# A change to a kernel

A Trainium2 kernel in Tile. Each change is traced through the code before it is run; then its result is given, and at the end why.

## The inputs

From the reference program:

~~~python
kernel_name = 'mk_gnn_preln_d1_gnn_r8_884bc8'
~~~

The reference program's inputs, by name, type and shape:

~~~text
x: float32 [12500, 128]
src: int32 [400000]
dst: int32 [400000]
edge_attr_32: float32 [400000, 32]
edge_weight1: float32 [400000, 1]
node_vec1: float32 [12500, 1]
L0_gnn_w_src: float32 [128, 128]
L0_gnn_b_src: float32 [128]
L0_gnn_w_dst: float32 [128, 128]
L0_gnn_fc_w1: float32 [32, 64]
L0_gnn_fc_b1: float32 [64]
L0_gnn_fc_w2: float32 [64, 64]
L0_gnn_fc_b2: float32 [64]
L0_gnn_fc_w3: float32 [64, 128]
L0_gnn_fc_b3: float32 [128]
L0_gnn_w_sep: float32 [128, 256]
L0_gnn_b_sep: float32 [256]
L0_gnn_alpha_dot: float32 [1, 8, 16]
L0_gnn_w_proj: float32 [128, 128]
L0_gnn_b_proj: float32 [128]
~~~

## The kernel

This version passes the check below. Parts that the changes do not touch are left out, as marked.

~~~python
from contextlib import ExitStack
import numpy as np
import concourse.bass as bass
import concourse.tile as tile
from concourse import mybir
from concourse.bass import ds
from concourse.masks import make_identity
from concourse._compat import with_exitstack
F32 = mybir.dt.float32
BF16 = mybir.dt.bfloat16
F32R = mybir.dt.float32r
I32 = mybir.dt.int32
# ... lines 13 to 15 left out
PSUM = bass.MemoryType.PSUM
DRAM = bass.MemoryType.DRAM
P = 128
C = 128
H = 8
RAD = 32
BANK = 512
FC = 64
ROW = C + H
RESTART = -(2.0**126)
SKIP = 2.0**20
LN_EPS = 1e-5
RP = 125
TPI = 125
SORT_T = 25
CH = 4
GRP = 16
T = 128
TS = 4
SEC = T * TS
W = 64
PR = 2 * SEC
MP = 8
MQ = 2 * MP
LAG = 12
RAW = 4
AHEAD = 13
# ... lines 43 to 48 stand in the diff
    x, src, dst = a["x"], a["src"], a["dst"]
    ea, ew = a["edge_attr_32"], a["edge_weight1"]
    N, E = x.shape[0], src.shape[0]
    NB = -(-N // P)
    NT = E // P
    RC = E // RP
    NS = -(-E // SEC)
    NP = NS // 2
# ... lines 57 to 59 left out
    dram = ctx.enter_context(tc.tile_pool(name="dram", bufs=1, space=DRAM))
    const = ctx.enter_context(tc.tile_pool(name="const", bufs=1))
    t_src = dram.tile([N, C], F32, name="t_src")
    t_dst = dram.tile([N + W, C], F32, name="t_dst")
    agg = dram.tile([N + W, ROW], F32, name="agg")
    xb = dram.tile([N, C], F32, name="xb")
# ... lines 66 to 72 stand in the diff
    src_s = dram.tile([E, 1], I32, name="src_s")
    ew_s = dram.tile([E, 1], F32, name="ew_s")
# ... lines 75 to 81 stand in the diff
    XG = 14
    groups = [(t, min(t + XG, NF)) for t in range(0, NF, XG)]
    x_v = x[0:NF * P, :].rearrange("(p t) c -> p t c", t=NF)
# ... lines 85 to 91 left out
    ident = const.tile([P, P], F32, name="ident")
# ... lines 93 to 107 left out
    part8 = const.tile([P, 1], F32, name="part8")
    nc.vector.tensor_scalar(part8, part, float(H), None, op0=ALU.mult)
    spread = const.tile([MQ, P], BF16, name="spread")
    below = const.tile([MQ, P], F32, name="below")
    nc.vector.tensor_scalar(below, lane[:MQ, :], part8[:MQ], None, op0=ALU.subtract)
# ... lines 113 to 118 stand in the diff
    def zero(i, z):
        av = agg[0:N, :].rearrange("(p t) c -> p (t c)", p=RP)
        nc.sync.dma_start(out=av[:, i * zc * ROW:(i + 1) * zc * ROW], in_=z)
        if i == 0:
            nc.sync.dma_start(out=agg[N:N + W, :], in_=z[:W, 0:ROW])
    NZ = N // RP // zc
    def mark():
        with tc.tile_pool(name="mark", bufs=1) as mp:
# ... lines 127 to 146 left out
    with tc.tile_pool(name="node", bufs=2) as np_, tc.tile_pool(name="node1", bufs=1) as n1, \
            tc.tile_pool(name="node_ps", bufs=2, space=PSUM) as nps, tc.manual_schedule():
# ... lines 149 to 165 left out
        CC = E // P
# ... lines 167 to 172 left out
        eb = n1.tile([P, NS, 2], I32, name="eb")
# ... lines 174 to 177 left out
        b_n, dot, heads, w1, b1, w2, b2, w3, b3, w_a, b_a, w_v, w_proj, b_out, b_v = wt.values()
        def load_targets():
            nc.sync.dma_start(out=cur[:, 1:CC + 1], in_=dst.rearrange("(p c) -> p c", p=P))
            at = dst[CC - 1:CC]
            with nc.allow_non_contiguous_dma(reason="single targets"):
# ... lines 183 to 191 left out
                nc.sync.dma_start(out=ends[h:NH, 16, :], in_=bass.AP(
                    at.tensor, at.offset, [[1, 1], [E - 1 - (NS - 1) * SEC, 2]]))
                at = dst[SEC:SEC + 1]
                nc.sync.dma_start(out=nexts[0:h], in_=bass.AP(at.tensor, at.offset, [[17 * SEC, h], [SEC, 17]]))
                at = dst[(h * 17 + 1) * SEC:(h * 17 + 1) * SEC + 1]
# ... lines 197 to 203 stand in the diff
        EARLY = (-(-2 * NS // P) - 2) * (P // 2)
        def load_limits():
            with nc.allow_non_contiguous_dma(reason="single targets"):
                at = dst[done(U0) * SEC:done(U0) * SEC + 1]
                nc.sync.dma_start(out=lim[:, 0:UNITS], in_=bass.AP(at.tensor, at.offset, [[1, 1], [8 * SEC, UNITS]]))
# ... lines 209 to 214 stand in the diff
                ap = a[name]
                if name == "b_src":
# ... lines 217 to 259 left out
            pt = nps.tile([P, 4, P], F32, name="pt")
# ... lines 261 to 321 left out
            pt = nps.tile([P, 4, P], F32, name="pt")
# ... lines 323 to 333 left out
        def falls(j):
            s0, s1 = j * CC // 4, (j + 1) * CC // 4
            nc.vector.tensor_tensor(gt[:, s0:s1], cur[:, s0:s1], cur[:, s0 + 1:s1 + 1], op=ALU.is_gt)
        def fits():
# ... lines 338 to 346 left out
            for o in range(0, CC, BANK):
                w = min(BANK, CC - o)
                nc.tensor.matmul(tot[:, :w], ones_b, gt[:, o:o + w], start=(o == 0), stop=False,
                                 skip_group_check=True)
# ... lines 351 to 363 stand in the diff
            nc.vector.tensor_copy(bad, sum_)
            nc.sync.dma_start(out=ends_d[:, 1:2 * NS + 1].rearrange("o (p c) -> (o p) c", p=NH),
                              in_=ends.rearrange("p s i -> p (s i)"))
            none = n1.tile([1, 2], I32, name="none")
# ... lines 368 to 377 left out
        NE = 2 * NS
        NC = -(-NE // P)
# ... lines 380 to 388 left out
        def places():
            on = n1.tile([NC, P], F32, name="on")
            nc.vector.tensor_tensor(on, to[:, 0, :], to[:, 1, :], op=ALU.is_equal)
            nc.vector.scalar_tensor_tensor(on, on, SKIP, to[:, 0, :], op0=ALU.mult, op1=ALU.add)
            pt = nps.tile([P, NC], F32, name="pb", bufs=1)
# ... lines 394 to 400 stand in the diff
        bare = const.tile([P, ROW], F32, name="bare")
        nc.vector.memset(bare, 0.0)
        bvb = n1.tile([C, P], F32, name="bvb")
        def spans():
            nc.vector.tensor_sub(far, eb[:, :, 1], eb[:, :, 0])
            for f in range(2):
                q = slice(f * W, (f + 1) * W)
# ... lines 408 to 416 stand in the diff
            nc.vector.tensor_add(b_out, pv[:, 0, :], b_out)
            nc.tensor.transpose(pv[:, 1, :], bvb, ident)
# ... lines 419 to 425 stand in the diff
        past = n1.tile([1, NX + 1 - E], BF16, name="past")
        def marks(j):
            s_ = slice(j * CC // 4, (j + 1) * CC // 4)
# ... lines 429 to 445 left out
        for i in range(Q):
# ... lines 447 to 472 left out
                raw_scales(i // 4 - 2, i // 4 - 1)
            if i == 19:
# ... lines 475 to 480 stand in the diff
            q = i - (Q - 10)
            products(i, 1)
# ... lines 483 to 490 left out
    def edges(src_r, ew_r, ea_t, key):
        dst_r = dstp[1:E + 1, :].rearrange("(t p) o -> t (p o)", p=P)
        nxt_r = dstp[2:E + 2, :].rearrange("(t p) o -> t (p o)", p=P)
        group = f"scatter_{key}"
        with tc.tile_pool(name=f"idx_{key}", bufs=1) as ip, \
                tc.tile_pool(name=f"ld_{key}", bufs=3) as lp, \
                tc.tile_pool(name=f"gt_{key}", bufs=4) as gp, \
                tc.tile_pool(name=f"sb_{key}", bufs=2) as sp, \
# ... lines 499 to 531 left out
                gs = gp.tile([P, CH, C], F32, name="gs")
# ... lines 533 to 673 left out
    def sort():
# ... lines 675 to 678 left out
        T = SORT_T
        with tc.tile_pool(name="so1", bufs=1) as k1, tc.tile_pool(name="so2", bufs=2) as k2, \
                tc.tile_pool(name="so_ps", bufs=1, space=PSUM) as kp:
# ... lines 682 to 689 left out
            above = k1.tile([P, P], F32, name="above")
# ... lines 691 to 737 left out
            with tc.For_i(0, NT // T, 1, name="place") as it:
# ... lines 739 to 743 left out
                for t in range(T):
                    lo, hi = digits(cols, t)
                    lp = kp.tile([P, P], F32, name="lp")
# ... lines 747 to 751 left out
                    at = k2.tile([P, NB], F32, name="at")
# ... lines 753 to 768 left out
                    for table, row, q in ((ea_s, e_t[:, t, :], 0), (ew_s, cols[:, 4, t:t + 1], 0),
                                          (src_s, ids[:, 1, t:t + 1], 0), (dstp, ids[:, 0, t:t + 1], 1)):
                        nc.gpsimd.indirect_dma_start(
                            out=table[:, :], in_=row, in_offset=None,
                            out_offset=bass.IndirectOffsetOnAxis(ap=pos[:, q:q + 1], axis=0))
    def windows():
# ... lines 775 to 779 left out
        with tc.tile_pool(name="ps", bufs=1, space=PSUM) as pp, \
                tc.manual_schedule(), ExitStack() as held, ExitStack() as work:
            lp = held.enter_context(tc.tile_pool(name="ld", bufs=2, side="right"))
            sp = work.enter_context(tc.tile_pool(name="wk2", bufs=2))
            bank = pp.tile([P, BANK], F32, name="misc")
# ... lines 785 to 792 stand in the diff
                ns = -(-n // TS)
                ri = lp.tile([P, 2, P], I32, name="ri")
                rb = lp.tile([P, 1], I32, name="rb")
# ... lines 796 to 811 left out
                rel[u] = sp.tile([P, T], F32, name="rel")
# ... lines 813 to 837 left out
                w_g[k] = lp.tile([P, PR], F32, name="w_b", bufs=3)
# ... lines 839 to 846 left out
            def split_md(k, i):
                if i == 0:
                    m3[k] = lp.tile([P, 2, C], F32R, name="m3")
                    nc.scalar.copy(m3[k][:, 0, :], md[k])
                else:
                    nc.vector.tensor_sub(m3[k][:, 1, :], md.pop(k), m3[k][:, 0, :])
            def gather(k, f):
# ... lines 854 to 860 stand in the diff
                for t in range(tiles(k, f)):
                    nc.gpsimd.indirect_dma_start(
                        out=gs[:, t, :], out_offset=None, in_=t_src[:, :],
                        in_offset=bass.IndirectOffsetOnAxis(ap=idx[:, t0 + t:t0 + t + 1], axis=0))
                gath[k, f] = gs
            def e_T(k):
                eTs[k] = sp.tile([P, 2 * T], F32, name="eT")
                nc.vector.transpose(eTs[k], e_g.pop(k))
            def mlp1(k):
                p1 = [pp.tile([P, 2 * T], F32, name="m1"), half[:, 0:2 * T]]
# ... lines 871 to 873 left out
                h1s[k] = sp.tile([P, 2, 2 * T], F32, name="h1")
# ... lines 875 to 877 left out
                p2 = pp.tile([P, 2, BANK], F32, name="p3")
# ... lines 879 to 889 left out
                ohT[k] = sp.tile([P, SEC], F32R, name="ohT")
# ... lines 891 to 893 left out
                p3s[k] = pp.tile([C, 2, BANK], F32, name="p3")
# ... lines 895 to 928 left out
            def alphas(k, f):
                pa = pp.tile([C, SEC], F32, name="pa")
# ... lines 931 to 934 left out
                return pa[:, 0:n], sl[:, 0:n]
            def alphas_sum(k, f, pa, sl):
                al = sp.tile([C, SEC], F32, name="al", bufs=6)[:, 0:tiles(k, f) * T]
                nc.vector.scalar_tensor_tensor(al, pa, 0.25, sl, op0=ALU.mult, op1=ALU.add)
# ... lines 939 to 964 stand in the diff
                    S_all[m] = sp.tile([P, SEC], F32, name="S")
                    at = sc_d[m % 2][0]
                    at = bass.AP(at.tensor, at.offset, [[32 * SEC, MQ], [SEC, H], [1, SEC]])
                    nc.sync.dma_start(out=S_all[m], in_=at)
            def load_sm(m):
                sms[m] = sp.tile([MQ, SEC + 1], BF16, name="sm")
                at = same[0:1, m * MQ * SEC:m * MQ * SEC + 1]
# ... lines 972 to 978 stand in the diff
                nc.vector.tensor_tensor_scan(Ms[m][:, 0, :], spread_marks(m, 0), S_all[m], RESTART,
                                             op0=ALU.add, op1=ALU.max)
            def softmax_down(m):
                M = Ms[m]
                nc.vector.tensor_tensor_scan(M[:, 1, ::-1], spread_marks(m, 1)[:, ::-1], M[:, 0, ::-1], RESTART,
                                             op0=ALU.add, op1=ALU.max)
            def softmax_exp(m):
                Ps[m] = sp.tile([P, SEC], F32, name="Pr", bufs=1)
                nc.scalar.activation(Ps[m], Ms[m][:, 0, :], AF.Exp)
            def softmax_sub(m):
# ... lines 989 to 1001 stand in the diff
                t0 = i * (TS // 2)
                for t in range(TS // 2):
                    nc.tensor.transpose(pt[:, t, :], Ps[m][:, (t0 + t) * T:(t0 + t + 1) * T], ident)
# ... lines 1005 to 1015 stand in the diff
                t0 = c % 16 * 8
                nc.vector.tensor_tensor(
                    ohs[c][:, :, 0:W - 1], lane[:T, 0:W - 1].unsqueeze(1).to_broadcast([T, 8, W - 1]),
                    loc[:, t0:t0 + 8].unsqueeze(2).to_broadcast([T, 8, W - 1]), op=ALU.is_equal)
# ... lines 1020 to 1023 left out
            def values(c, f):
                V = pp.tile([T, TS, C], F32, name="V") if c < NP - LAG else \
                    pp.tile([T, TS, C], F32, name=f"pm{f}")
                n = tiles(c, f)
# ... lines 1028 to 1034 stand in the diff
                    Pem[c // MP][:, 0:n, q, :].unsqueeze(3).to_broadcast([T, n, H, C // H]))
            def sums(c):
                acc = half[:, 0:ROW]
                for t in range(TS):
# ... lines 1039 to 1046 left out
                accs[c] = ob
            def store_win(c):
                nc.sync.dma_start(out=win[c * P:(c + 1) * P, :], in_=accs[c])
# ... lines 1050 to 1073 stand in the diff
                nc.vector.tensor_mul(q, q, r[:n].unsqueeze(3).to_broadcast([n, 4, H, C // H]))
            def unit_turn(u, pool, bank):
                n, g = unit_rows(u)[2], gu.pop(u)
# ... lines 1077 to 1083 stand in the diff
                py = pp.tile([P, 4, C], F32, name=bank)
                for t in range(4):
                    nc.tensor.matmul(py[:n, t, :], qT[:, t, :n], w_proj, start=True, stop=True)
                pys[u] = py
            def unit_out(u):
                n0, n1, n = unit_rows(u)
                y = xs.pop(u)
                nc.vector.tensor_add(y[:n], pys.pop(u)[:n], y[:n])
                nc.sync.dma_start(out=out[n0:n1, :].rearrange("(p t) c -> p t c", t=4), in_=y[:n])
            LAST_M = (NP - 1) // MP
# ... lines 1094 to 1097 left out
            def width(g):
                return min(P, NE - g * P)
# ... lines 1100 to 1103 left out
                nodes[g] = sp.tile([P, P + 2], I32, name="node", bufs=2)
                nc.sync.dma_start(out=nodes[g][:, 0:w + 2], in_=ends_d[0:1, e0:e0 + w + 2].to_broadcast([P, w + 2]))
            def block_load(g):
                w, e0 = width(g), g * P
                if g not in nodes:
                    block_nodes(g)
# ... lines 1110 to 1116 stand in the diff
                rrs[g] = sp.tile([P, ROW], F32, name="rr", bufs=1)
                for i in range(2):
                    nc.sync.dma_start(out=rrs[g][i * q:(i + 1) * q, :], in_=rows_w[s:s + q, i * (W - 1), :])
            def block_maxima(g):
                w, node = width(g), nodes.pop(g)
# ... lines 1122 to 1132 left out
            def block_factors(g):
                w, up, mx = width(g), ups[g], mxs[g][:, 0:width(g)]
                de = des[g] = sp.tile([P, P], F32, name="de", bufs=2)[:, 0:w]
                nc.vector.tensor_add(de, up[:, 0:w], cuts.pop(g)[:, 0:w])
                nc.vector.tensor_sub(de, de, up[:, 1:1 + w])
                nc.vector.tensor_sub(mx, mx, up[:, 1:1 + w])
            def block_exp(g):
                nc.scalar.activation(des[g], des[g], AF.Exp)
                mx = mxs[g][:, 0:width(g)]
                nc.scalar.activation(mx, mx, AF.Exp)
            def block_columns(g):
                w, rr = width(g), rrs.pop(g)
                rx = sp.tile([P, C], F32, name="rx", bufs=1)
                nc.scalar.copy(rx[:w].rearrange("p (h k) -> p h k", h=H),
                               rr[:w, C:ROW].unsqueeze(2).to_broadcast([w, H, C // H]))
                pt = small()
                nc.tensor.transpose(pt[:, 0, 0:w], rr[:w, 0:C], ident[:w, :w])
                nc.tensor.transpose(pt[:, 1, 0:w], rx[:w, :], ident[:w, :w])
                mx = mxs.pop(g)
                nc.vector.tensor_mul(mx[:, 1:w:2], mx[:, 1:w:2], differ.pop(g)[:, 1:w:2])
                tots[g] = [sp.tile([P, P], F32, name=n, bufs=2) for n in ("rn", "rd")]
                for k, r in enumerate(tots[g]):
                    nc.vector.tensor_mul(r[:, 0:w].rearrange("p (s i) -> p i s", i=2),
                                         pt[:, k, 0:w].rearrange("p (i s) -> p i s", i=2),
                                         mx[:, 0:w].rearrange("p (s i) -> p i s", i=2))
            def block_totals(g):
                w, de = width(g), des.pop(g)
                for k, r in enumerate(tots[g]):
                    nc.vector.tensor_tensor_scan(r[:, 0:w], de, r[:, 0:w],
                                                 tots[g - 1][k][:, P - 1:P] if g else 0.0, op0=ALU.mult, op1=ALU.add)
            def block_quotients(g):
                w = width(g)
                qe[g] = sp.tile([P, P], F32, name="qe", bufs=1)
                q = qe[g][:, 0:w]
                nc.vector.tensor_scalar(q, tots[g][1][:, 0:w], 1e-16, None, op0=ALU.add)
                nc.vector.reciprocal(q, q)
                nc.vector.tensor_mul(q, q, tots[g][0][:, 0:w])
            def block_rows_out(g, ob):
                w = width(g)
                po = small().rearrange("p k q -> p (k q)")
                nc.tensor.matmul(po[:w, 0:C], qe.pop(g)[:, 0:w], w_proj, start=True, stop=True)
                nc.vector.tensor_add(ob[:w, :], po[:w, 0:C], b_out[:w])
            def block_out(g):
                ob = sp.tile([P, C], F32, name="obk", bufs=1)
                block_rows_out(g, ob)
                nc.sync.dma_start(out=obs_d[g * P:(g + 1) * P, :], in_=ob)
# ... lines 1179 to 1185 stand in the diff
                tc.add_to_no_dep_group("combined", st.ins)
# ... lines 1187 to 1198 stand in the diff
            def has(k):
                return 0 <= k < NP
# ... lines 1201 to 1204 left out
                load_w(k)
            def step(k):
# ... lines 1207 to 1213 stand in the diff
                    prep_load(0)
                if has(k + 2) and k >= 0:
                    load_w(k + 2)
                if has(k + 4) and k + 4 >= 2:
                    load_md(k + 4)
                if k % 2 and k >= -1 and has(k + 3):
# ... lines 1220 to 1226 stand in the diff
                if k == 4:
                    prep_make(0)
                if k % 16 == 7 and has(k + 9):
# ... lines 1230 to 1247 left out
                if has(k):
                    sources(k, 0)
                if has(k + 2):
# ... lines 1251 to 1256 stand in the diff
                    alphas_sum(k - 1, 0, *sl)
                if has(k + 2):
# ... lines 1259 to 1273 left out
                if has(c - 1):
                    sums(c - 1)
                    if k >= NP:
                        if k == NP + LAG:
# ... lines 1278 to 1285 stand in the diff
                    scores(k - 2)
                if k == NP:
# ... lines 1288 to 1303 left out
                if has(k - 1) and k < NP:
                    alphas_sum(k - 1, 1, *sl)
                if k == NP:
                    nc.scalar.activation(warm, eps[0:1, :], AF.Exp)
# ... lines 1308 to 1313 stand in the diff
                    softmax_T(m - 1, 0)
                if has(k + 1):
                    mlp2(k + 1)
                if has(k - MP):
# ... lines 1318 to 1324 left out
            last = NC - 1
            for k in range(-5, NP):
                step(k)
                if k == NP - 4:
                    block_load(last - 1)
                if k == NP - 2:
                    block_maxima(last - 1)
# ... lines 1332 to 1348 stand in the diff
                for i in range(2):
                    nc.sync.dma_start(out=rrs[last][i * q:(i + 1) * q - 2, :],
                                      in_=rows_w[s:s + q - 2, i * (W - 1), :])
            def last_rows_2():
                q = width(last) // 2
                for i in range(2):
# ... lines 1355 to 1371 stand in the diff
            for k in range(NP, NP + LAG + 1):
# ... lines 1373 to 1393 stand in the diff
    def load_xb(x_fin):
        for t0, t1 in groups:
# ... lines 1396 to 1399 left out
    def final(fp, x_fin, turned, product):
        ends_q = [1, 3] + list(range(6, Q, 3)) + [Q]
        parts = [(quads[a][0], quads[b - 1][1]) for a, b in zip([0] + ends_q, ends_q)]
        at = [next(j for j, (t0, t1) in enumerate(parts) if t0 <= q0 < t1) for q0, _ in quads]
        gs, qTs = {}, {}
        def load_g(j):
            t0, t1 = parts[j]
            gs[j] = fp.tile([P, t1 - t0, ROW], F32, name=f"g{j}", bufs=1)
# ... lines 1408 to 1430 left out
            qTs[i] = fp.tile([P, 4, P], F32, name="qT")
# ... lines 1432 to 1445 left out
        made = 0
# ... lines 1447 to 1457 left out
    with fit.Else():
        with tc.tile_pool(name="none", bufs=1) as op:
# ... lines 1460 to 1468 left out
        with tc.tile_pool(name="bias", bufs=1) as op:
            bias = op.tile([RP, C], F32, name="bias")
# ... lines 1471 to 1484 left out
        with tc.tile_pool(name="fin_b", bufs=3) as fp, tc.tile_pool(name="fin1_b", bufs=1) as f1, \
                tc.tile_pool(name="fin_ps", bufs=2, space=PSUM) as fps, tc.manual_schedule():
# ... lines 1487 to 1489 left out
            final(fp, x_fin, lambda i: fps.tile([P, 4, P], F32, name="pt"),
                  lambda i: fps.tile([P, 4, C], F32, name="py"))
# ... lines 1492 to 1522 left out
~~~

## The check

Each version is built for the chip and then run in the instruction-level simulator with its race detector on. The run must end, and the outputs must be finite and agree with the reference within bounds. A version can fail by a data race, a semaphore race, a deadlock, NaN or inf, wrong values, a read of memory that it has not written, or a refusal by the build. The simulator fills memory that was never written with NaN and refuses most reads of bytes that still belong to an earlier tile. Tile gives a tile its slot at its first write; tiles of one tag take their slots in the order in which the code first writes them, while other ready work may be reordered; a deadlock over slots is found when the kernel is built.

## Change 1, to the kernel above

~~~diff
--- before.py
+++ after.py
@@ -43,6 +43,8 @@
 UNIT = 512
 UNITS = 23
 U0 = 306
+DIRECT = 13
+GSB = 5
 @with_exitstack
 def gnn_kernel(ctx: ExitStack, tc: tile.TileContext, a: dict, out: bass.AP):
     nc = tc.nc
@@ -66,7 +68,8 @@
     win = dram.tile([NS * W, ROW], F32, name="win")
     obs_d = dram.tile([2 * NS, C], F32, name="obs_d")
     ends_d = dram.tile([1, 2 * NS + 2], I32, name="ends_d")
-    max_d = dram.tile([H, 2 * NS], F32, name="max_d")
+    MW = 2 * MQ * -(-NP // MP)
+    max_d = dram.tile([H, MW], F32, name="max_d")
     sc_d = [dram.tile([MP // 2, P, SEC], F32, name=f"sc_d{i}") for i in range(2)]
     dstp = dram.tile([E + 2, 1], I32, name="dstp")
     same = dram.tile([1, NX + 1], BF16, name="same")
@@ -75,7 +78,9 @@
     ea_s = dram.tile([E, RAD], F32, name="ea_s")
     def done(k):
         return 2 * (k - LAG - 2) + 2
-    assert done(U0 + 4 * (UNITS - 1)) < NS and UNITS * UNIT + P * 4 >= N - UNIT
+    D = NP - DIRECT
+    IN_AGG = done(U0 + 4 * (UNITS - 1)) // 2
+    assert D < IN_AGG and done(U0 + 4 * (UNITS - 1)) < NS and UNITS * UNIT + P * 4 >= N - UNIT
     NF = N // P
     tail = N - NF * P
     assert NB == NF + 1
@@ -113,6 +118,9 @@
     above = const.tile([MQ, P], F32, name="above")
     nc.vector.tensor_scalar(above, below, 0.0, None, op0=ALU.is_ge)
     nc.vector.scalar_tensor_tensor(spread, below, float(H), above, op0=ALU.is_lt, op1=ALU.mult)
+    spread4 = const.tile([MQ, P], BF16, name="spread4")
+    nc.vector.tensor_copy(spread4.rearrange("i (j b h) -> i j b h", j=4, b=4),
+                          spread.rearrange("i (b j h) -> i j b h", b=4, j=4))
     zc = 5
     assert N % RP == 0 and N // RP % zc == 0
     base = const.tile([1, 2, NP], I32, name="base")
@@ -197,7 +205,7 @@
                 nc.sync.dma_start(out=nexts[h:NH, 0:16], in_=bass.AP(at.tensor, at.offset, [[1, 1], [SEC, 16]]))
         nexts = n1.tile([NH, 17], I32, name="nexts")
         nc.vector.memset(nexts, 0)
-        lim = n1.tile([1, UNITS + 2], I32, name="lim")
+        lim = n1.tile([1, UNITS + 3], I32, name="lim")
         thr = n1.tile([1, UNITS], F32, name="thr")
         nc.gpsimd.iota(thr, pattern=[[UNIT, UNITS]], base=UNIT, channel_multiplier=0,
                        allow_small_or_imprecise_dtypes=True)
@@ -209,6 +217,7 @@
                 nc.sync.dma_start(out=lim[:, UNITS:UNITS + 1], in_=dst[EARLY * SEC:EARLY * SEC + 1].unsqueeze(0))
                 nc.sync.dma_start(out=lim[:, UNITS + 1:UNITS + 2],
                                   in_=dst[(NS - 1) * SEC:(NS - 1) * SEC + 1].unsqueeze(0))
+                nc.sync.dma_start(out=lim[:, UNITS + 2:UNITS + 3], in_=dst[2 * D * SEC:2 * D * SEC + 1].unsqueeze(0))
         def weights_list():
             pairs = []
             for name, t in wt.items():
@@ -351,13 +360,15 @@
             nc.tensor.matmul(tot[:, 0:1], cnt, ones[:, 0:1], start=False, stop=True, skip_group_check=True)
             sum_ = n1.tile([1, 1], F32, name="sum_")
             nc.vector.tensor_reduce(sum_, tot, AX.X, ALU.add)
-            miss = n1.tile([1, UNITS + 3], F32, name="miss")
+            miss = n1.tile([1, UNITS + 4], F32, name="miss")
             nc.vector.tensor_tensor(miss[:, 0:UNITS], lim[:, 0:UNITS], thr, op=ALU.is_lt)
             nc.vector.tensor_scalar(miss[:, UNITS:UNITS + 1], lim[:, UNITS:UNITS + 1], float(UNITS * UNIT), None,
                                     op0=ALU.is_ge)
             nc.vector.tensor_scalar(miss[:, UNITS + 1:UNITS + 2], lim[:, UNITS + 1:UNITS + 2], float(N - W + 1), None,
                                     op0=ALU.is_lt)
             nc.vector.tensor_copy(miss[:, UNITS + 2:UNITS + 3], ends[0:1, 0, 0:1])
+            nc.vector.tensor_scalar(miss[:, UNITS + 3:UNITS + 4], lim[:, UNITS + 2:UNITS + 3], float(UNITS * UNIT),
+                                    None, op0=ALU.is_gt)
             more_ = n1.tile([1, 1], F32, name="more_")
             nc.vector.tensor_reduce(more_, miss, AX.X, ALU.add)
             nc.vector.tensor_add(sum_, sum_, more_)
@@ -394,7 +405,10 @@
             nc.tensor.transpose(pt, on, ident[:NC, :NC])
             nc.vector.tensor_copy(ids, pt)
         w_score = const.tile([C, C], F32, name="w_score")
-        w_s = const.tile([C, 32], F32, name="w_s")
+        w_s4 = const.tile([C, 4, 32], F32, name="w_s4")
+        w_s = w_s4[:, 0, :]
+        w_all = n1.tile([C, 32], F32, name="w_all")
+        ids_d = const.tile([P, DIRECT], I32, name="ids_d")
         b_s = const.tile([P, 1], F32, name="b_s")
         tgt = const.tile([P, NP], F32, name="tgt")
         far = const.tile([P, NS], BF16, name="far")
@@ -408,9 +422,27 @@
                 nc.vector.tensor_scalar(tgt[q, :], eb[q, f::2, 0], part[q, :], float(f * W),
                                         op0=ALU.add, op1=ALU.subtract)
             nc.vector.tensor_scalar(w_score, heads, dot, 0.8, op0=ALU.mult, op1=ALU.mult)
-            nc.vector.memset(w_s, 0.0)
-            nc.vector.tensor_copy(w_s[:, 0:H], w_score[:, 0:C:C // H])
+            nc.vector.memset(w_s4, 0.0)
+            for b in range(4):
+                nc.vector.tensor_copy(w_s4[:, b, b * H:(b + 1) * H], w_score[:, 0:C:C // H])
+                nc.vector.tensor_copy(w_all[:, b * H:(b + 1) * H], w_score[:, 0:C:C // H])
             nc.vector.tensor_copy(bvb, b_v.to_broadcast([C, P]))
+        def direct_ids():
+            nodes_d = n1.tile([P, 3, DIRECT], F32, name="nodes_d")
+            hide = n1.tile([P, DIRECT], F32, name="hide")
+            nc.vector.memset(nodes_d, SKIP)
+            for f in range(2):
+                q = slice(f * W, (f + 1) * W)
+                for e, s0, i in ((0, 2 * D + f, 0), (1, 2 * D + f, 1), (2, 2 * D + f + 1, 0)):
+                    n = len(range(s0, NS, 2))
+                    nc.vector.tensor_copy(nodes_d[q, e, 0:n], eb[q, s0::2, i])
+            t = tgt[:, D:NP]
+            nc.vector.tensor_tensor(hide, t, nodes_d[:, 2, :], op=ALU.is_ge)
+            for e in range(2):
+                nc.vector.tensor_tensor(nodes_d[:, e, :], t, nodes_d[:, e, :], op=ALU.is_equal)
+                nc.vector.tensor_add(hide, hide, nodes_d[:, e, :])
+            nc.vector.scalar_tensor_tensor(hide, hide, SKIP, t, op0=ALU.mult, op1=ALU.add)
+            nc.vector.tensor_copy(ids_d, hide)
         def cuts():
             pv = nps.tile([P, 4, P], F32, name="pt")
             nc.tensor.matmul(pv[:, 0, :], bvb, w_proj, start=True, stop=True)
@@ -419,7 +451,7 @@
             nc.vector.tensor_scalar(bare[:, 0:C], pv[:, 1, :], -1e-16, None, op0=ALU.mult)
             pb = nps.tile([P, 1], F32, name="pb", bufs=1)
             for j in range(4):
-                nc.tensor.matmul(pb[32 * j:32 * j + 32, :], w_s, b_a, start=True, stop=True)
+                nc.tensor.matmul(pb[32 * j:32 * j + 32, :], w_all, b_a, start=True, stop=True)
             nc.vector.tensor_scalar(b_s, pb, 0.25, None, op0=ALU.mult)
             places()
         sm = n1.tile([P, CC], BF16, name="sm")
@@ -475,6 +507,8 @@
                 spans()
             if i == 21:
                 cuts()
+            if i == 22:
+                direct_ids()
         for t in range(Q, 4 * RQ):
             raw_gather(t)
         for i in range(Q - 10, Q):
@@ -785,8 +819,9 @@
             warm = sp.tile([1, 1], F32, name="warm", bufs=1)
             half = bank[:, 0:BANK // 2]
             prep, d_g, w_g, md, gath = {}, {}, {}, {}, {}
-            eTs, h1s, h2s, ohT, m3, mTs, als, S_all, sms, Ps, Pem, pvx, ohs, accs, xs, Ms, pms, p3s, rads, rel, locs, made, gu, qTs, pys = (
-                {} for _ in range(25))
+            dqs, eTs, h1s, h2s, ohT, m3, mTs, als, S_all, sms, Ps, Pem, pvx, ohs, accs, xs, Ms, pms, p3s, rads, rel, locs, made, gu, qTs, pys = (
+                {} for _ in range(26))
+            ready, late_out = [], []
             def prep_load(u):
                 t0 = u * P
                 n = min(P, NT - t0)
@@ -854,7 +889,7 @@
                 if k < RAW:
                     return
                 gs = early[k][:, f * SEC:(f + 1) * SEC].rearrange("p (t c) -> p t c", c=C) if k < AHEAD else \
-                    lp.tile([P, TS, C], F32, name=f"gs{f}", bufs=5)
+                    lp.tile([P, TS, C], F32, name=f"gs{f}", bufs=GSB)
                 u = k // 16
                 idx = prep[u]
                 t0 = (k % 16 * 2 + f) * TS
@@ -939,26 +974,26 @@
                 als[2 * k + f] = al
             def scores(k):
                 ps = pp.tile([P, SEC], F32, name="m1")
+                m, b = k // MP, k % MP // 2
                 js = range(4 if has(k) else 2)
                 ns = [tiles(k - 1 + j // 2, j % 2) * T for j in js]
                 for j in js:
-                    nc.tensor.matmul(ps[32 * j:32 * j + 32, 0:ns[j]], w_s, als.pop(2 * k - 2 + j),
-                                     start=True, stop=True)
-                Sp = sp.tile([P, SEC], F32, name="Sp")
-                m, b = k // MP, k % MP // 2
+                    nc.tensor.matmul(ps[32 * j:32 * j + 32, 0:ns[j]], w_s4[:, b if m == LAST_M else 0, :],
+                                     als.pop(2 * k - 2 + j), start=True, stop=True)
                 if m == LAST_M:
                     if b == 0:
                         S_all[m] = sp.tile([P, SEC], F32, name="S")
-                        nc.vector.memset(S_all[m], 0.0)
-                    for j0 in range(0, len(ns), 2):
-                        for n0, n1, j1 in ((0, ns[j0 + 1], j0 + 2), (ns[j0 + 1], ns[j0], j0 + 1)):
-                            if n0 < n1:
-                                q = slice(32 * j0, 32 * j1)
-                                nc.scalar.activation(Sp[q, n0:n1], ps[q, n0:n1], AF.Identity, bias=b_s[q], scale=1.0)
+                        nc.scalar.activation(S_all[m], ps, AF.Identity, bias=b_s, scale=1.0)
+                        return
+                    S = S_all[m]
+                    if min(ns) == SEC:
+                        nc.vector.tensor_add(S, ps, S)
+                        return
                     for j in js:
-                        q = 32 * b + H * j
-                        nc.scalar.dma_start(out=S_all[m][q:q + H, 0:ns[j]], in_=Sp[32 * j:32 * j + H, 0:ns[j]])
+                        q = slice(32 * j, 32 * j + 32)
+                        nc.vector.tensor_add(S[q, 0:ns[j]], ps[q, 0:ns[j]], S[q, 0:ns[j]])
                     return
+                Sp = sp.tile([P, SEC], F32, name="Sp", bufs=1)
                 nc.scalar.activation(Sp, ps, AF.Identity, bias=b_s, scale=1.0)
                 nc.sync.dma_start(out=sc_d[m % 2][b], in_=Sp)
                 if b == MP // 2 - 1:
@@ -972,7 +1007,7 @@
                 nc.sync.dma_start(out=sms[m], in_=bass.AP(at.tensor, at.offset, [[SEC, MQ], [1, SEC + 1]]))
             def spread_marks(m, o):
                 pt = pp.tile([P, SEC], F32, name="m1")
-                nc.tensor.matmul(pt, spread, sms[m][:, o:o + SEC], start=True, stop=True)
+                nc.tensor.matmul(pt, spread4 if m == LAST_M else spread, sms[m][:, o:o + SEC], start=True, stop=True)
                 return pt
             def softmax_up(m):
                 Ms[m] = sp.tile([P, 2, SEC], F32, name="M", bufs=1)
@@ -989,13 +1024,27 @@
                 M = Ms[m]
                 nc.vector.tensor_sub(M[:, 0, :], S_all[m], M[:, 1, :])
                 with nc.allow_non_contiguous_dma(reason="the maxima at the sections' ends"):
-                    n = min(MQ, NS - m * MQ)
-                    whole = MQ if n == MQ else n - 1
-                    for e, q0, q1, o in ((0, 0, n, 0), (1, 0, whole, SEC - 1),
-                                         (1, whole, n, E - 1 - (NS - 1) * SEC)):
+                    if m == LAST_M:
+                        at = max_d[0:1, 0:1]
+                        n = NS - m * MQ - 1
+                        j, b = n % 4, n // 4
+                        parts = [(0, 0, 4, 4, 0)]
+                        parts += [(1, j0, j1, nb, SEC - 1) for j0, j1, nb in ((0, j, 4), (j, j + 1, b), (j + 1, 4, 4))
+                                  if j1 > j0]
+                        for e, j0, j1, nb, o in parts:
+                            nc.sync.dma_start(
+                                out=bass.AP(at.tensor, at.offset + (m * MQ + j0) * 2 + e,
+                                            [[2, j1 - j0], [8, nb], [MW, H], [1, 1]]),
+                                in_=M[32 * j0:32 * (j1 - 1) + nb * H, 1, o:o + 1])
+                        q = 32 * j + b * H
+                        nc.sync.dma_start(
+                            out=bass.AP(at.tensor, at.offset + (m * MQ + n) * 2 + 1, [[MW, H], [1, 1]]),
+                            in_=M[q:q + H, 1, E - 1 - (NS - 1) * SEC:E - (NS - 1) * SEC])
+                        return
+                    for e, q0, q1, o in ((0, 0, MQ, 0), (1, 0, MQ, SEC - 1)):
                         if q1 > q0:
                             at = max_d[0:1, (m * MQ + q0) * 2 + e:(m * MQ + q0) * 2 + e + 1]
-                            at = bass.AP(at.tensor, at.offset, [[2, q1 - q0], [2 * NS, H], [1, 1]])
+                            at = bass.AP(at.tensor, at.offset, [[2, q1 - q0], [MW, H], [1, 1]])
                             nc.sync.dma_start(out=at, in_=M[q0 * H:q1 * H, 1, o:o + 1])
             def softmax_T(m, i):
                 pt = half[:T, :].rearrange("p (t q) -> p t q", t=TS // 2)
@@ -1005,11 +1054,13 @@
                 if i == 0:
                     Pem[m] = sp.tile([T, TS, MQ, H], F32, name="Pem")
                 nc.scalar.copy(Pem[m][:, t0:t0 + TS // 2].rearrange("p t q h -> p t (q h)"), pt)
+            def place_of(c, f):
+                q = c % MP * 2 + f
+                return q if c // MP < LAST_M else 4 * (q % 4) + q // 4
             def weights(c):
                 pvx[c] = sp.tile([T, 2, TS, ROW], F32, name="pvx")
-                q = c % MP * 2
                 for f in range(2):
-                    nc.scalar.copy(pvx[c][:, f, :, C:ROW], Pem[c // MP][:, :, q + f, :])
+                    nc.scalar.copy(pvx[c][:, f, :, C:ROW], Pem[c // MP][:, :, place_of(c, f), :])
             def one_hot(c):
                 loc = locs[c // 16]
                 ohs[c] = sp.tile([T, 8, W], F32, name="oh", bufs=2)
@@ -1028,7 +1079,7 @@
                 for t in range(n):
                     o = f * SEC + t * T
                     nc.tensor.matmul(V[:, t, :], mTs[c][:, o:o + T], w_v, start=True, stop=True)
-                q = c % MP * 2 + f
+                q = place_of(c, f)
                 nc.vector.tensor_mul(
                     pvx[c][:, f, 0:n, 0:C].rearrange("p t (h k) -> p t h k", h=H),
                     V[:, 0:n, :].rearrange("p t (h k) -> p t h k", h=H),
@@ -1050,24 +1101,55 @@
             def store(c, f):
                 at = nc.sync.value_load(base[0:1, f, c:c + 1])
                 nc.sync.dma_start(out=agg[ds(at, W - 1), :], in_=accs[c][f * W:(f + 1) * W - 1, :])
+            def direct_quotients(c):
+                o = accs[c]
+                rd = sp.tile([P, H], F32, name="dr")
+                nc.vector.tensor_scalar(rd, o[:, C:ROW], 1e-16, None, op0=ALU.add)
+                nc.vector.reciprocal(rd, rd)
+                dqs[c] = sp.tile([P, C], F32, name="dq")
+                nc.vector.tensor_mul(dqs[c].rearrange("p (h k) -> p h k", h=H),
+                                     o[:, 0:C].rearrange("p (h k) -> p h k", h=H),
+                                     rd.unsqueeze(2).to_broadcast([P, H, C // H]))
+            def direct_turn(c):
+                pys[c] = pp.tile([P, SEC], F32, name="m1")
+                nc.tensor.transpose(pys[c][:, 0:P], dqs.pop(c), ident)
+                qTs[c] = sp.tile([P, C], F32, name="dT")
+                nc.scalar.copy(qTs[c], pys[c][:, 0:P])
+            def direct_out(c):
+                py = pys.pop(c)[:, P:2 * P]
+                nc.tensor.matmul(py, qTs.pop(c), w_proj, start=True, stop=True)
+                y = xw_at(c)
+                nc.vector.tensor_add(y, py, y)
+                ready.append(c)
+                if late_out:
+                    direct_scatter()
+            def direct_scatter():
+                for c in ready:
+                    st = nc.gpsimd.indirect_dma_start(
+                        out=out[:, :], in_=xw_at(c), in_offset=None,
+                        out_offset=bass.IndirectOffsetOnAxis(ap=ids_d[:, c - D:c - D + 1], axis=0),
+                        bounds_check=N - 1, oob_is_err=False)
+                    tc.declare_no_dep(st.ins, group="combined", reason="each node's row is written once")
+                    tc.add_to_no_dep_group("combined", st.ins)
+                ready.clear()
             def unit_rows(u):
                 n0, n1 = u * UNIT, min((u + 1) * UNIT, N)
                 assert (n1 - n0) % 4 == 0
                 return n0, n1, (n1 - n0) // 4
             def load_unit(u, pool):
                 n0, n1, n = unit_rows(u)
-                gu[u] = pool.tile([P, 4, ROW], F32, name="gu", bufs=1 if u < UNITS else 2)
-                (nc.gpsimd if u == UNITS - 1 else nc.sync).dma_start(out=gu[u][:n], in_=agg[n0:n1, :].rearrange("(p t) c -> p t c", t=4))
+                gu[u] = pool.tile([P, 4, ROW], F32, name="gu", bufs=1)
+                nc.sync.dma_start(out=gu[u][:n], in_=agg[n0:n1, :].rearrange("(p t) c -> p t c", t=4))
             def load_x(u, pool):
                 n0, n1, n = unit_rows(u)
-                xs[u] = pool.tile([P, 4, C], F32, name="xs", bufs=1 if u < UNITS else 2)
-                (nc.gpsimd if u >= UNITS - 1 else nc.sync).dma_start(out=xs[u][:n], in_=x[n0:n1, :].rearrange("(p t) c -> p t c", t=4))
+                xs[u] = pool.tile([P, 4, C], F32, name="xs", bufs=1)
+                (nc.scalar if u == UNITS - 1 else nc.sync).dma_start(out=xs[u][:n], in_=x[n0:n1, :].rearrange("(p t) c -> p t c", t=4))
             def unit_bias(u):
                 n = unit_rows(u)[2]
                 nc.vector.tensor_add(xs[u][:n], xs[u][:n], b_out[:n].unsqueeze(1).to_broadcast([n, 4, C]))
             def unit_quotients(u, pool):
                 n, g = unit_rows(u)[2], gu[u]
-                r = pool.tile([P, 4, H], F32, name="ru", bufs=1 if u < UNITS else 2)
+                r = pool.tile([P, 4, H], F32, name="ru", bufs=1)
                 nc.vector.tensor_scalar(r[:n], g[:n, :, C:ROW], 1e-16, None, op0=ALU.add)
                 nc.vector.reciprocal(r[:n], r[:n])
                 q = g[:n, :, 0:C].rearrange("p t (h k) -> p t h k", h=H)
@@ -1077,7 +1159,7 @@
                 pt = pp.tile([P, 4, P], F32, name=bank)
                 for t in range(4):
                     nc.tensor.transpose(pt[:, t, :n], g[:n, t, 0:C], ident[:n, :n])
-                qTs[u] = pool.tile([P, 4, P], F32, name="qT", bufs=1 if u < UNITS else 2)
+                qTs[u] = pool.tile([P, 4, P], F32, name="qT", bufs=1)
                 nc.scalar.copy(qTs[u][:, :, :n], pt[:, :, :n])
             def unit_product(u, bank):
                 n, qT = unit_rows(u)[2], qTs.pop(u)
@@ -1110,7 +1192,7 @@
                 mxs[g] = sp.tile([P, P], F32, name="mx", bufs=2)
                 at = max_d[0:1, e0:e0 + 1]
                 nc.sync.dma_start(out=mxs[g][:, 0:w], in_=bass.AP(
-                    at.tensor, at.offset, [[NE, H], [0, C // H], [1, w]]))
+                    at.tensor, at.offset, [[MW, H], [0, C // H], [1, w]]))
             def block_rows(g):
                 q = width(g) // 2
                 s = g * (P // 2)
@@ -1179,7 +1261,7 @@
             def scatter(g):
                 w = width(g)
                 st = nc.gpsimd.indirect_dma_start(
-                    out=out[:, :], in_=ye[:w, g, :], in_offset=None,
+                    out=out[:, :], in_=ye_at(g)[:w, :], in_offset=None,
                     out_offset=bass.IndirectOffsetOnAxis(ap=ids[:w, g:g + 1], axis=0),
                     bounds_check=N - 1, oob_is_err=False)
                 tc.declare_no_dep(st.ins, group="combined", reason="each node's row is written once")
@@ -1187,12 +1269,21 @@
             def rows_x(g):
                 w = width(g)
                 nc.gpsimd.indirect_dma_start(
-                    out=xe[:w, g, :], out_offset=None, in_=x[:, :],
+                    out=xe_at(g)[:w, :], out_offset=None, in_=x[:, :],
                     in_offset=bass.IndirectOffsetOnAxis(ap=ids[:w, g:g + 1], axis=0),
                     bounds_check=N - 1, oob_is_err=False)
-            def add_rows(g0, g1):
-                w = width(g1 - 1)
-                nc.vector.tensor_add(ye[:w, g0:g1, :], ye[:w, g0:g1, :], xe[:w, g0:g1, :])
+            def rows_dx(c):
+                nc.gpsimd.indirect_dma_start(
+                    out=xw_at(c), out_offset=None, in_=x[:, :],
+                    in_offset=bass.IndirectOffsetOnAxis(ap=ids_d[:, c - D:c - D + 1], axis=0),
+                    bounds_check=N - 1, oob_is_err=False)
+            big = {}
+            def xw_at(c):
+                return big["xw", (c - D) // TS][:, (c - D) % TS, :]
+            def xe_at(g):
+                return big["xe", g // TS][:, g % TS, :]
+            def ye_at(g):
+                return big["ye", g // 8][:, g % 8 * C:(g % 8 + 1) * C]
             stages = {0: lambda g: (block_load(g), block_rows(g)), 2: block_maxima, 4: block_factors,
                       6: block_columns, 7: block_totals, 8: block_quotients, 9: block_out}
             assert LAST_M * MP == (NC - 1) * SB and NP - LAST_M * MP < MP and LATE + (NC - 3) * SB + 9 < NP and (LATE + 5) % MP == 3
@@ -1207,7 +1298,8 @@
                 c = k - LAG
                 if has(c - 2) and k <= NP:
                     store_win(c - 2)
-                    store(c - 2, 0)
+                    if c - 2 < IN_AGG:
+                        store(c - 2, 0)
                 if k % 16 == 4 and has(k + 12):
                     prep_load((k + 12) // 16)
                 if k == 2:
@@ -1220,7 +1312,7 @@
                     load_d((k + 3) // 2)
                 if has(k) and k % MP == 4:
                     load_sm(k // MP)
-                if has(c - 2) and k <= NP:
+                if has(c - 2) and k <= NP and c - 2 < IN_AGG:
                     store(c - 2, 1)
                 if k % 16 == 8 and has(k + 8):
                     prep_turn((k + 8) // 16)
@@ -1251,6 +1343,8 @@
                     gather(k + 2, 0)
                 if unit and q == 2:
                     unit_turn(u, sp, "m1")
+                if c - 2 >= D and has(c - 2):
+                    direct_turn(c - 2)
                 if has(k + 1):
                     split_md(k + 1, 1)
                 if has(k - 1):
@@ -1278,8 +1372,11 @@
                             last_rows_2()
                         else:
                             store_win(c - 1)
-                        store(c - 1, 0)
-                        store(c - 1, 1)
+                        if c - 1 < IN_AGG:
+                            store(c - 1, 0)
+                            store(c - 1, 1)
+                    if c - 1 >= D:
+                        direct_quotients(c - 1)
                 if has(c):
                     one_hot(c)
                 if 0 <= k - 2 < NP - 1 and k % 2 == 1:
@@ -1308,6 +1405,11 @@
                 if unit and q == 2:
                     unit_product(u, "m1")
                     unit_out(u)
+                    if u == UNITS - 1:
+                        late_out.append(u)
+                        direct_scatter()
+                if c - 2 >= D and has(c - 2):
+                    direct_out(c - 2)
                 if has(k):
                     message(k)
                 if has(k - MP) and r == 3:
@@ -1332,17 +1434,30 @@
                     block_nodes(last)
                 if k == NP - 1:
                     block_factors(last - 1)
-            held.close()
-            tail_pool = held.enter_context(tc.tile_pool(name="fin1", bufs=1, side="right"))
-            ye = tail_pool.tile([P, NC, C], F32, name="ye")
-            xe = tail_pool.tile([P, NC, C], F32, name="xe")
-            rest = range(UNITS, -(-N // UNIT))
-            nc.gpsimd.dma_start(out=ye[:, 0:last - 1, :],
-                                in_=obs_d[0:(last - 1) * P, :].rearrange("(g p) c -> p g c", p=P))
-            for u in rest:
-                load_x(u, tail_pool)
+            for i in range(-(-DIRECT // TS)):
+                big["xw", i] = lp.tile([P, TS, C], F32, name="gs0", bufs=GSB)
+            for i in range(-(-NC // TS)):
+                big["xe", i] = lp.tile([P, TS, C], F32, name="gs1", bufs=GSB)
+            for i in range(2):
+                big["ye", i] = lp.tile([P, PR], F32, name="w_b", bufs=3)
+            for c in range(D, NP):
+                rows_dx(c)
+            g0 = min(8, last - 1)
+            nc.gpsimd.dma_start(out=big["ye", 0][:, 0:g0 * C].rearrange("p (g c) -> p g c", c=C),
+                                in_=obs_d[0:g0 * P, :].rearrange("(g p) c -> p g c", p=P))
+            nc.gpsimd.dma_start(out=big["ye", 1][:, 0:(last - 1 - g0) * C].rearrange("p (g c) -> p g c", c=C),
+                                in_=obs_d[g0 * P:(last - 1) * P, :].rearrange("(g p) c -> p g c", p=P))
+            for i in range(-(-DIRECT // TS)):
+                n = min(TS, DIRECT - i * TS)
+                nc.gpsimd.tensor_tensor(big["xw", i][:, 0:n, :], big["xw", i][:, 0:n, :],
+                                        b_out.unsqueeze(1).to_broadcast([P, n, C]), op=ALU.add)
             for g in range(NC):
                 rows_x(g)
+            def sum_rows():
+                for g in range(0, last - 1, TS):
+                    n = min(TS, last - 1 - g)
+                    v = big["ye", g // 8][:, g % 8 * C:(g % 8 + n) * C].rearrange("p (g c) -> p g c", c=C)
+                    nc.gpsimd.tensor_tensor(v, v, big["xe", g // TS][:, 0:n, :], op=ALU.add)
             def last_rows():
                 q, s = width(last) // 2, last * (P // 2)
                 rrs[last] = sp.tile([P, ROW], F32, name="rr", bufs=1)
@@ -1355,17 +1470,18 @@
                     nc.scalar.dma_start(out=rrs[last][(i + 1) * q - 2:(i + 1) * q, :],
                                       in_=accs[NP - 1][i * (W - 1):i * (W - 1) + W + 1:W, :])
             def rows_end(g):
-                block_rows_out(g, ye[:, g, :])
-                add_rows(g, g + 1)
+                w, y = width(g), ye_at(g)
+                block_rows_out(g, y)
+                nc.vector.tensor_add(y[:w, :], y[:w, :], xe_at(g)[:w, :])
             jobs = {
                 3: lambda: block_exp(last - 1),
                 4: lambda: block_load(last),
                 6: lambda: (block_maxima(last), block_rows(last - 1)),
-                7: lambda: (block_columns(last - 1), block_factors(last)),
-                8: lambda: (block_totals(last - 1), block_quotients(last - 1), block_exp(last),
-                            add_rows(0, last - 1), [scatter(g) for g in range(last - 1)]),
-                9: lambda: rows_end(last - 1),
-                10: lambda: [unit_bias(u) for u in rest],
+                7: lambda: (sum_rows(), [scatter(g) for g in range(last - 1)]),
+                8: lambda: (block_factors(last), block_exp(last)),
+                9: lambda: block_columns(last - 1),
+                10: lambda: (block_totals(last - 1), block_quotients(last - 1)),
+                LAG: lambda: (rows_end(last - 1), scatter(last - 1)),
                 LAG - 1: last_rows,
             }
             assert SB * (NC - 1) + LAG + 1 == NP + 6
@@ -1373,21 +1489,13 @@
                 step(k)
                 if k - NP in jobs:
                     jobs[k - NP]()
-            for u in rest:
-                load_unit(u, tail_pool)
+            direct_turn(NP - 1)
+            direct_out(NP - 1)
             block_columns(last)
-            for u in rest:
-                unit_quotients(u, tail_pool)
-            for u, t in zip(rest, ("pm0", "pm1")):
-                unit_turn(u, tail_pool, t)
             block_totals(last)
             block_quotients(last)
-            for u, t in zip(rest, ("V", "pa")):
-                unit_product(u, t)
-                unit_out(u)
             rows_end(last)
-            for g in range(last - 1, NC):
-                scatter(g)
+            scatter(last)
             work.close()
     out_v = out[0:NF * P, :].rearrange("(p t) c -> p t c", t=NF)
     agg_v = agg[0:NF * P, :].rearrange("(p t) c -> p t c", t=NF)
~~~

### Trace

1. The diff, in order.
   - New constants `DIRECT = 13` and `GSB = 5`.
   - `max_d` is widened to `MW`. `D` and `IN_AGG` are added, with an assert.
   - `spread4` is the permuted head map. `lim` and `miss` each grow by one column.
   - `w_s4`, `w_all`, `ids_d` and `direct_ids` are new.
   - `scores` for `LAST_M` now accumulates into `S`. The maxima stores are rewritten, and `place_of` is added.
   - `direct_quotients`, `direct_turn` (PSUM tag `m1`), `direct_out` and `direct_scatter` are new.
   - The unit pools go to `bufs=1`, and some DMAs change engine.
   - `xe`, `ye` and `xw` move into slots of `gs0`, `gs1` and `w_b`. The tail units are removed.
   - `step` gains direct calls, and the jobs are reordered.

2. Sizes. The asserts bound N by 12800, and N must be a multiple of 625. `SB * (NC - 1) + LAG + 1 == NP + 6` and the other asserts are met by E = 400000. That gives NS = 782, NP = 391, NE = 1564, NC = 13 and LAST_M = 48 (384 = 48·8, so SB = 32). Hence D = 378, `done(394)` = 762 and IN_AGG = 381. The assert `D < IN_AGG` holds. MW = 2·16·49 = 1568, at least NE.

3. Is the permuted layout consistent? Normal row: 8(4b+j)+h. Last group: 32j+8b+h. `w_s4[:, b, b*H:(b+1)*H]` puts the heads of batch b at columns 8b, and j selects the 32-row quadrant. The `spread4` rearrangement maps (b j h) to (j b h). `place_of` gives 4·(q%4)+q//4, so q = 5 maps to 4·1+1 = 5 and q = 6 to 9. These agree with 32j+8b. Bias goes in once, at b = 0, over all 128 rows; `w_all` fills every batch's eight rows, so `b_s` is right in all of them. This closes.

4. Are the maxima written to the right places? n = 782−768−1 = 13, so j = 1 and b = 3. The e = 0 part writes 16 sections, up to column 1566, inside MW. For e = 1 the parts are (0,1,4), (1,2,3) and (2,4,4). For j = 1 there are three blocks, sections 1, 5 and 9, and section 13 is written apart from row 32+24 = 56. The readers use `[MW, H]`. Closed by the stride match.

5. Who writes `S` beyond the short section? `S_all[m]` gets a full-width activation at b = 0, where all four matmuls are of width 512. Later batches add only `0:ns[j]`, and the rest keeps finite values. Each vector add has one PSUM input and one SBUF input, which is legal.

6. Which nodes go out twice? Unit 22 writes nodes up to 11775. The windows from 378 scatter into `out` as well. `direct_scatter` is first called after `unit_out(22)`, when `late_out` is filled. Only the scatters join the no-dependency group in the printed lines, so a scatter still waits for the unit's write. The new `miss` term requires `dst[2*D*SEC]` to be at most 11776, so every later node lies in a direct window.

7. Slots of the moved buffers. `xw` takes 4 of 5 `gs0` slots, `xe` 4 of 5 `gs1` slots, `ye` 2 of 3 `w_b` slots. `ye` 0 holds groups 0 to 7 in 1024 floats, and `ye` 1 holds groups 8 to 12 in 640. The gathers and weight loads for window 390 come at step 388, before these allocations. Rows with a `SKIP` id are not written by `rows_dx`, yet the GpSimd add reads them; their results are dropped by the scatter's bounds check. Whether the simulator objects to that read is not settled by the printed lines. The replaced `xe` was filled by the same kind of bounded gather.

8. PSUM tag `m1`. The pool is `tc.tile_pool(name="ps", bufs=1, space=PSUM)`. Tags: `misc` 1 bank, `m1` 1, `p3` 2, `V` 1, `pa` 1, `pm0` 1, `pm1` 1: eight banks, which the Trainium skill's PSUM page gives as the whole memory. So `m1` has exactly one slot.

9. How long does a direct tile hold it? `direct_turn` writes `pys[c][:, 0:P]` by a transpose. `direct_out` later pops the same tile, writes `[:, P:2*P]` by matmul, and reads it in `tensor_add(y, py, y)`. The slot is free only after that add.

10. Does any `m1` tile get its first write between the two calls? In `step` the printed order is:
    - `if unit and q == 2: unit_turn(u, sp, "m1")`
    - `if c - 2 >= D and has(c - 2): direct_turn(c - 2)`
    - further on, `if unit and q == 2: unit_product(u, "m1")` and `unit_out(u)`
    - only then `direct_out(c - 2)`.

    `unit_product` creates `pp.tile([P, 4, C], F32, name=bank)` with bank `m1`, inside the interval.

11. Do both conditions hold in one step? Direct calls run for k−14 ≥ 378, so from k = 392 to 403. Unit 22 needs `done(394)` = 762 sections. Stores of window k−14 happen at step k, and window 380 is stored at k = 394. The load therefore belongs to step 394 = U0+4·22 or later, and its q == 2 step follows, by this spacing k = 396. The exact definitions of `unit` and `q` are left out, but a correct unit 22 cannot reach its turn before 394. At k = 396 the direct window is 382, inside 378..390.

12. Steps at k = 396 by hand. `unit_turn(22)` takes `m1`, the ScalarE copy reads it, and it is released. `direct_turn(382)` takes `m1` with its transpose. `unit_product(22)` issues four matmuls into a new `m1` tile, and these need window 382's tile released. That release needs the add in `direct_out(382)`, which needs the matmul into columns 128..255, placed on TensorE after the four. Could it be moved ahead? The block is under `tc.manual_schedule()`, and the product's tile is first written before it in the code. The Trainium skill states that matmuls run in program order. The cycle is: product matmul → release of `pys[382]` → direct add → direct matmul → product matmul.

13. Earlier trips: at k = 392 no unit product is at q == 2 under the 4-step spacing from 306 (392−306 = 86, q = 2). That is wrong: 86 mod 4 = 2, so unit 21 has its q == 2 step at 392, with window 378 direct. The same cycle therefore already appears there. At k = 391 no direct call runs. After the loop, `direct_turn(390)` and `direct_out(390)` are adjacent and close.

14. Weighing: the layout, maxima and double-write questions close; the skipped rows remain a lesser doubt. The one-slot `m1` cycle at k = 392, and again at k = 396, does not depend on timing and is met while the schedule is being built. The forecast is a deadlock over the `m1` slot.

Verdict before the run: it deadlocks (chance of passing: 7 in 100).

### Result

The version deadlocked.

~~~text
DeadlockException: Deadlock detected!
Tile m1_54359 (needed by I-54360, InstMatmult from kernel.py::1168) is waiting for a slot of tag 'm1' (without tag= or offset=, a tile's tag is its name) of pool 'ps' (bufs=1); all of that tag's slots are held by m1_54324.
If the tiles on a line above must be live at the same time, raise bufs= for their tag or give some of them another tag.
  line 1628, in kernel: with tile.TileContext(nc) as tc:
~~~

## Trying a fix

Steps 9 to 13 found it. Counted from the hunk header, line 1168 is the matmul in `unit_product`: it needs `m1_54359`, while `m1_54324`, by that order window 378's `pys` tile, holds the one slot. Turn and product need separate, short-lived tiles.

~~~diff
--- before.py
+++ after.py
@@ -1112,10 +1112,10 @@
                                      rd.unsqueeze(2).to_broadcast([P, H, C // H]))
             def direct_turn(c):
-                pys[c] = pp.tile([P, SEC], F32, name="m1")
-                nc.tensor.transpose(pys[c][:, 0:P], dqs.pop(c), ident)
+                pt = pp.tile([P, SEC], F32, name="m1")
+                nc.tensor.transpose(pt[:, 0:P], dqs.pop(c), ident)
                 qTs[c] = sp.tile([P, C], F32, name="dT")
-                nc.scalar.copy(qTs[c], pys[c][:, 0:P])
+                nc.scalar.copy(qTs[c], pt[:, 0:P])
             def direct_out(c):
-                py = pys.pop(c)[:, P:2 * P]
+                py = pp.tile([P, SEC], F32, name="m1")[:, 0:P]
                 nc.tensor.matmul(py, qTs.pop(c), w_proj, start=True, stop=True)
                 y = xw_at(c)
~~~

The turn's tile is now released by the ScalarE copy into `dT`, and the product's tile by the add in `direct_out`, so neither spans another `m1` first write, left-out ones likely included. The bank count stays at eight and SBUF is unchanged. The risk is a second fault that the deadlock hid: the slots taken for `xw`, `xe` and `ye`, the bounded gathers' skipped rows, or the reordered jobs. None of these shows a definite fault. Chance of passing: 79 in 100.

The patched version was refused by the build.

~~~text
ValueError: Unable to balance aps with more than 3 dims for APs max_d_67 and M_54407 with shapes [4, 4, 8, 1] and [128, 1, 1, 1]; aps [[2, 4], [8, 4], [1568, 8], [1, 1]] and [[1024, 128], [1, 1], [1, 1], [1, 1]]
  Generated at kernel.py:1035
  line 1628, in kernel: with tile.TileContext(nc) as tc:
~~~

### A second try, on top of the first

The run reports no deadlock over `m1` any more; a fault that the first one hid now shows. At line 1035 the DMA from `M_54407` into `max_d_67` pairs a source of 128 partitions, one element each, with an output pattern of four dimensions, `[[2, 4], [8, 4], [1568, 8], [1, 1]]`. That is the `e = 0` entry of the new `parts` in `softmax_sub`: four `j`, four `b`, eight heads and the element. The build does not balance more than three. The `e = 1` entry `(j + 1, 4, 4)` spans `j` 2 and 3 and has the same form. A repair must drop the `j` dimension. Rows of one `j` are contiguous from `32 * j`, so one DMA per `j` needs only `[[8, nb], [MW, H], [1, 1]]`, the form of the normal group's accepted store.

~~~diff
--- before.py
+++ after.py
@@ -1029,12 +1029,11 @@
                         n = NS - m * MQ - 1
                         j, b = n % 4, n // 4
-                        parts = [(0, 0, 4, 4, 0)]
-                        parts += [(1, j0, j1, nb, SEC - 1) for j0, j1, nb in ((0, j, 4), (j, j + 1, b), (j + 1, 4, 4))
-                                  if j1 > j0]
-                        for e, j0, j1, nb, o in parts:
+                        parts = [(0, j0, 4, 0) for j0 in range(4)]
+                        parts += [(1, j0, b if j0 == j else 4, SEC - 1) for j0 in range(4)]
+                        for e, j0, nb, o in parts:
                             nc.sync.dma_start(
                                 out=bass.AP(at.tensor, at.offset + (m * MQ + j0) * 2 + e,
-                                            [[2, j1 - j0], [8, nb], [MW, H], [1, 1]]),
-                                in_=M[32 * j0:32 * (j1 - 1) + nb * H, 1, o:o + 1])
+                                            [[8, nb], [MW, H], [1, 1]]),
+                                in_=M[32 * j0:32 * j0 + nb * H, 1, o:o + 1])
                         q = 32 * j + b * H
                         nc.sync.dma_start(
~~~

Each store now covers one quadrant: 32 rows, or 24 for `j` = 1 at the sections' ends, against a three-dimensional output whose product is the same count. The same columns of `max_d` are written, each once, and the short section keeps its own store. Eight DMAs replace four, in the same step, with no new tile. What remains open is whether the build was the last hurdle: skipped rows in `xw` and `xe`, and values at the seam, are still untested. Chance of passing: 77 in 100.

The patched version passed the check.

The passing run confirms both mends together; no run tested the `parts` hunk alone, and the patched version was not run on a chip. The patch cures both faults, at the cost of four more DMAs for the maxima. "need separate, short-lived tiles" is too strong: adjacent calls with one tile, as after the loop, would close too. So is "must drop the `j` dimension": reordering `max_d`'s columns, with readers to match, is another place.

## Why change 1 failed

The rule for the first fault comes from its message: a tile waits while all its tag's slots are held, and `ps` has `bufs=1`. Before the change no direct tile existed, and `unit_product` and `unit_out`, called one after the other, closed their own `m1` tile.

The rule for the second fault comes from the second message: the two patterns of a DMA cannot be balanced with more than three dimensions. Before the change, sections lay in `M` in rising order of rows, so one step covered them and the output was `[[2, q1 - q0], [2 * NS, H], [1, 1]]`. The new row order, 32j + 8b + h, split the section number into j and b and added a dimension. The deadlock had stopped the build before this was reported.

On a chip. The build stops while the instructions are being ordered, so no program exists and nothing reaches a chip.

The trace in hindsight. The forecast was right about the first fault. Step 10 decided it, by placing `unit_product` between the two direct calls; step 13 moved the first meeting to k = 392, which fits the message, though the message prints no k.

Step 11 is false in "window 380 is stored at k = 394": from k = 391 the code runs `store(c - 1, 0)`, so window 380 is stored at k = 393. Step 13 is false in "At k = 391 no direct call runs": c − 1 = 378 there, so `direct_quotients(378)` runs. For the same reason step 11's "from k = 392 to 403" holds only for `direct_turn` and `direct_out`.

Steps 11 and 13 took the unit spacing from `done(U0 + 4 * (UNITS - 1))`, since the lines that define `unit` and `q` are left out. Step 4 checked where the maxima go and wrote "Closed by the stride match", but did not count the dimensions of the pattern, and step 14 counted the maxima as closed; the second fault lay there. Step 7's doubt about skipped rows did not stop the check: the patched version passed with those lines untouched.

To carry over. When a new helper keeps a tile live across two calls, list every first write of its tag between the calls, including tags passed as arguments, and count the tiles live together against the tag's `bufs`, in the steps where the guards hold together. With `bufs=1`, a single other first write in between closes a cycle if the tile's release is ordered after it. When a permuted layout splits one index of a DMA pattern in two, count the dimensions as well as the addresses.
